# A change to a kernel

A Trainium2 kernel in raw Bass. Each change is traced through the code before it is run; then its result is given, and at the end why.

## The inputs

The reference program's inputs, by name, type and shape:

~~~text
L0_attn_resid_pre: float32 [8, 512, 256]
L0_attn_Wq: float32 [2048, 256]
L0_attn_Wk: float32 [2048, 256]
L0_attn_Wv: float32 [2048, 256]
L0_attn_Wo: float32 [256, 2048]
L0_ffn_weight: float32 [256, 256]
L0_ffn_scale: float32 [256]
L1_attn_Wq: float32 [256, 256]
L1_attn_Wk: float32 [256, 256]
L1_attn_Wv: float32 [256, 256]
L1_attn_Wo: float32 [256, 256]
L1_attn_rms_w: float32 [256]
L1_ffn_router_weight: float32 [8, 256]
L1_ffn_gate_up_proj: float32 [8, 352, 256]
L1_ffn_down_proj: float32 [8, 256, 176]
L1_ffn_sh_gate_w: float32 [704, 256]
L1_ffn_sh_up_w: float32 [704, 256]
L1_ffn_sh_down_w: float32 [256, 704]
L1_ffn_shared_gate_w: float32 [1, 256]
~~~

## The kernel

This version passes the check below. Parts that the changes do not touch are left out, as marked.

~~~python
from contextlib import ExitStack
import numpy as np
import concourse.bass as bass
from concourse import mybir
F32 = mybir.dt.float32
F32R = mybir.dt.float32r
ALU = mybir.AluOpType
ACT = mybir.ActivationFunctionType
AX = mybir.AxisListType
P = 128
D = 256
KC = D // P
S = 512
T = S // P
# ... lines 15 to 20 left out
PASSES = ((1, 0), (0, 1), (0, 0))
# ... lines 22 to 25 left out
    def sb(self, name, shape, dt=F32):
        return self.stack.enter_context(self.nc.sbuf_tensor(self.prefix + name, shape, dt))
    def ps(self, name, shape, dt=F32):
        return self.stack.enter_context(self.nc.psum_tensor(self.prefix + name, shape, dt))
    def sem(self, name):
        return self.stack.enter_context(self.nc.semaphore(self.prefix + name))
def softmax_attention(nc, x_tokens, x_t, w_heads, slopes, y_scratch):
    batches = x_tokens.shape[0] - 1
    with ExitStack() as stack:
        m = Space(nc, stack, "attention_")
        w_qk = m.sb("w_qk", [P, H0 * 2 * 2 * KC * DH], F32R)
        w_v = [m.sb(f"w_v_{x}", [P, KC, H0 * DH], F32R) for x in ("hi", "lo")]
        w_o = [m.sb(f"w_o_{x}", [P, H0 * D], F32R) for x in ("hi", "lo")]
        split_weights(nc, w_heads, w_qk, w_v, w_o)
        attend(nc, m, batches, x_tokens, x_t, slopes, y_scratch, w_qk, w_v, w_o)
def split_weights(nc, w_heads, w_qk, w_v, w_o):
    SLOTS = 4
    QK, V, O = 2 * KC * DH, KC * DH, D
    with ExitStack() as stack:
# ... lines 45 to 64 left out
        def _(act):
            for h in range(H0):
                act.wait_ge(loaded[h % SLOTS], 16 * (h // SLOTS + 1))
                for n, (dst, at, size) in enumerate(parts(h, HI)):
                    last = act.activation(dst, piece(h % SLOTS, at, size), ACT.Copy)
# ... lines 70 to 77 left out
def attend(nc, m, batches, x_tokens, x_t, slopes, y_scratch, w_qk, w_v, w_o):
    QK = 2 * KC * DH
    stage = [m.sb(f"w_stage_{s}", [P, 2, 2, KC, DH], F32R) for s in "ab"]
    xt_raw = m.sb("xt_raw", [P, KC, S])
    xt = [m.sb(f"xt_{x}", [P, KC, S], F32R) for x in ("hi", "lo")]
    y = m.sb("y_tokens", [P, T, D])
    q = [[m.sb(f"q_{s}_{x}", [P, S], F32R) for x in ("hi", "lo")] for s in "ab"]
    k = [[m.sb(f"k_{s}_{x}", [P, S], F32R) for x in ("hi", "lo")] for s in "ab"]
    v = [m.sb(f"v_{x}", [P, T, 2 * DH], F32R) for x in ("hi", "lo")]
    z = [m.sb(f"z_{x}", [P, S], F32R) for x in ("hi", "lo")]
    pt = [m.sb(f"probs_t_{x}", [P, T, S], F32R) for x in ("hi", "lo")]
# ... lines 89 to 91 left out
    distance = m.sb("distance", [P, S])
    bias = [m.sb(f"bias_{s}", [P, S]) for s in "ab"]
    slope = m.sb("slope", [P, H0])
    ident = m.sb("ident", [P, P])
    count = bias[0][:].bitcast(mybir.dt.int32)
    zeros = m.sb("zeros", [P, 2], F32R)
# ... lines 98 to 100 left out
    scores = [m.ps(f"scores_{i}", [P, S]) for i in range(2)]
    turned = [m.ps(f"turned_{i}", [P, S]) for i in range(2)]
    proj = [m.ps(f"proj_{i}", [P, S]) for i in range(2)]
    out = [m.ps(f"out_{i}", [P, 2, D]) for i in range(2)]
# ... lines 105 to 124 left out
    def _(sp):
        def weights(head):
# ... lines 127 to 133 left out
        load_stage(0, weights(0))
        load_stage(1, weights(1))
        sp.dma_start(slope[:], slopes).then_inc(consts, 16)
        sp.sem_inc(y_stored, 1)
        def step(n, next_a, next_b):
            sp.wait_ge(proj_ready, n + 2)
            load_stage(0, weights(next_a))
            sp.wait_ge(proj_ready, n + AHEAD + K_B + 1)
            load_stage(1, weights(next_b))
# ... lines 143 to 158 left out
    def _(pool):
        pool.memset(ident[:], 0.0).then_inc(consts, 1)
        pool.memset(zeros[:].bitcast(F32), 0.0).then_inc(consts, 1)
        pool.iota(count[:], pattern=[[-1, S]], base=S - P, channel_multiplier=0).then_inc(consts, 1)
        pool.wait_ge(consts, 16 + 3)
        pool.affine_select(ident[:], ident[:], compare_op=ALU.not_equal, fill=1.0, base=0,
# ... lines 165 to 167 left out
        pool.affine_select(distance[:], distance[:], compare_op=ALU.is_ge, fill=MASKED, base=S - P,
                           pattern=[[-1, S]], channel_multiplier=1).then_inc(consts, 1)
        pool.wait_ge(consts, 16 + 6)
        def head_bias(slot, head):
            s = slope[:, bass.ds(head, 1)].broadcast_to([P, S])
            pool.tensor_tensor(bias[slot][:], distance[:], s, ALU.mult).then_inc(bias_ready, HEAD_UNIT)
        def normalise(tile, slot):
            for t in range(T):
                pool.wait_ge(inverse_done, tile + t + 1)
                pool.sem_inc(pool_passed, 1)
# ... lines 178 to 195 left out
    def _(pe):
        def projection(unit, slot, which):
            for n, (a, b) in enumerate((p, c) for c in range(KC) for p in PASSES):
# ... lines 199 to 201 left out
        def values(half, col):
            for t in range(2):
                at = (2 * half + t) * P
                for n, (a, c) in enumerate((p, c) for c in range(KC) for p in PASSES):
# ... lines 206 to 209 left out
        def score_tile(slot, t):
            for n, a in enumerate(PASSES):
# ... lines 212 to 214 left out
        def turn(tile, tiles=range(T)):
            for t in tiles:
                pe.wait_ge(probs_ready, tile + t + 1)
                pe.wait_ge(turned_low, tile + t - 1 + FREE)
                for c in range(t + 1):
                    last = pe.transpose(turned[t % 2][:, c * P:(c + 1) * P],
                                        probs[:, AT[t] + c * P:AT[t] + (c + 1) * P], ident[:])
                last.then_inc(turned_ready, 1)
        def attended(unit, slot, number):
            for c in range(T):
                if unit == Z_A and c % 2 == 0:
                    pe.wait_ge(proj_low, number + AHEAD + (V_0 if c == 0 else V_1) + 1)
                for n, a in enumerate(PASSES):
                    last = pe.matmul(proj[unit % 2][:, c * P:S], v[a[0]][:, c, slot * DH:(slot + 1) * DH],
                                     pt[a[1]][:, c, c * P:S], start=(c == 0 and n == 0),
                                     stop=(c == T - 1 and n == 2))
            last.then_inc(proj_ready, 1)
        def project_out(col, tiles=range(T)):
            for t in tiles:
                for a in PASSES:
                    last = pe.matmul(out[t // 2][:, t % 2], z[a[0]][:, t * P:(t + 1) * P],
                                     w_o[a[1]][:, bass.ds(col, D)], start=False, stop=False,
                                     skip_group_check=True)
            return last
        def clear_out():
            for bank in out:
                pe.matmul(bank[:, 0, 0:2], w_qk[:, 0:P], zeros[:], start=True, stop=True,
# ... lines 242 to 255 left out
        def step(b, n, i, first_pair=False, last_pair=False):
# ... lines 257 to 287 left out
            project_out(i * (2 * D), (0, 1))
            turn(n + T, (2, 3))
            project_out(i * (2 * D), (2, 3))
# ... lines 291 to 298 left out
            last = project_out(i * (2 * D) + D)
# ... lines 300 to 307 left out
    def unit_target(number, unit):
        bank = proj[number % 2][:]
# ... lines 310 to 318 left out
    def _(act):
        def split_x(b):
            act.wait_ge(xt_in, 16 * b + 16)
            act.activation(xt[HI][:], xt_raw[:], ACT.Copy).then_inc(xt_high, 1)
        def unit_high(number, unit, before=0):
            bank, dst, scale = unit_target(number, unit)
            act.wait_ge(proj_ready, before + number + 1)
            act.activation(dst[HI], bank, ACT.Copy, scale=scale).then_inc(proj_high, 1)
# ... lines 327 to 332 left out
        def turned_to_high(tile, tiles):
            for t in tiles:
                act.wait_ge(turned_ready, tile + t + 1)
                act.activation(pt[HI][:, 0:t + 1, t * P:(t + 1) * P],
                               turned[t % 2][:, 0:WIDTH[t]].rearrange("p (c n) -> p c n", c=t + 1),
                               ACT.Copy).then_inc(turned_high, 1)
        split_x(0)
        for number, unit in enumerate((Q_A, K_A)):
            unit_high(number, unit)
# ... lines 342 to 375 left out
    def _(dve):
# ... lines 377 to 379 left out
        def unit_low(number, unit, before=0):
            bank, dst, scale = unit_target(number, unit)
            dve.wait_ge(proj_high, before + number + 1)
# ... lines 383 to 387 left out
        def clip(tile, t, first=False):
            dve.wait_ge(scores_ready, tile + t + 1)
            if not first:
# ... lines 391 to 393 left out
        def add_bias(tile, slot, t, biases):
# ... lines 395 to 397 left out
            dve.sem_inc(dve_passed, 1)
            p = probs[:, AT[t]:AT[t] + WIDTH[t]]
            c = slot * T + t
            dve.tensor_tensor_reduce(p, p, bias[slot][:, S - WIDTH[t]:S], 1.0, BIG, ALU.add, ALU.min,
# ... lines 402 to 412 left out
        def softmax(tile, slot, biases, between, first=False):
            clip(tile, 0, first)
            clip(tile, 1, first)
# ... lines 416 to 420 left out
            clip(tile, 2, first)
            clip(tile, 3, first)
# ... lines 423 to 432 left out
        dve.sem_inc(y_ready, 1)
        split_x(0)
        for number, unit in enumerate((Q_A, K_A)):
            unit_low(number, unit)
        softmax(0, 0, HEAD_UNIT, (nothing, nothing, nothing), first=True)
# ... lines 438 to 460 left out
            last.then_inc(y_ready, 1)
H1 = 16
E1 = D // H1
PAD = 32
BLOCKS = H1 * PAD // P
PER_BLOCK = H1 // BLOCKS
LN_EPS, RMS_EPS, NORM_EPS = 1e-5, 1e-5, 1e-7
MAX_NORM = 0.99
EXPERTS = 8
I_MOE, I_SHARED = 176, 704
ROWS = P // EXPERTS
# ... lines 472 to 480 stand in the diff
        m = Space(nc, stack, "block_one_")
        resident = dict(
# ... lines 483 to 494 stand in the diff
    cos, sin = m.sb("cos", [P, T, E1]), m.sb("sin", [P, T, E1])
    decay = m.sb("decay", [P, PER_BLOCK, BLOCKS * P])
    q_decay = m.sb("q_decay", [P, BLOCKS * P])
    k_decay = m.sb("k_decay", [P, H1])
    own_head = m.sb("own_head", [P, P])
    chunk_decay = m.sb("chunk_decay", [P, BLOCKS])
    spread = m.sb("spread", [P, 2, P])
    ident = m.sb("ident", [P, P])
    descending = m.sb("descending", [P, T, EXPERTS])
    power = m.sb("power", [P, 2, T])
    x1 = m.sb("x1", [P, T, D])
    x2 = m.sb("x2", [P, T, D])
    x3 = m.sb("x3", [P, T, D])
    masked = m.sb("masked_scores", [P, PER_BLOCK, BLOCKS * P])
    x1t = masked[:, 0:KC]
    total = masked[:, KC:].rearrange("p a (b d) -> p (a b) d", d=D)
    x2_squares = total
    x2t = [m.sb(f"x2t_{x}", [P, KC, S], F32R) for x in ("hi", "lo")]
    x3t = [m.sb(f"x3t_{x}", [P, KC, S], F32R) for x in ("hi", "lo")]
# ... lines 514 to 520 left out
    attn_t = qt
    attn_t_squares = kt
    ffn_scale = masked[:, 0, 0:D]
    update = masked[:, 0]
    state = m.sb("state", [P, BLOCKS, P])
    ones = m.sb("ones", [P, 1])
    stats, moments = m.sb("stats", [P, T, 6]), m.sb("moments", [P, T, 2])
    variance, inverse = m.sb("variance", [P, T]), m.sb("inverse", [P, T])
    squares = m.sb("squares", [P, T])
    norm = m.sb("norm", [P, 8, T])
    attn_variance, attn_inverse = m.sb("attn_variance", [P, T]), m.sb("attn_inverse", [P, T])
    logits = m.sb("logits", [P, T, ROUTER])
# ... lines 533 to 539 stand in the diff
    hidden_split = [[m.sb(f"hidden_{x}_{i}", [P, S], F32R) for x in ("hi", "lo")] for i in range(SLOTS)]
    BANKS = 4
    bank = [m.ps(f"bank_{i}", [P, 512]) for i in range(BANKS)]
    gate_bank, up_bank = m.ps("gate_bank", [P, S]), m.ps("up_bank", [P, S])
    out = [m.ps(f"out_{i}", [P, 2, D]) for i in range(2)]
    first_loaded, loaded = m.sem("first_loaded"), m.sem("loaded")
    ffn_scaled, consts = m.sem("ffn_scaled"), m.sem("consts")
    raw_loaded = [m.sem(f"raw_{i}_loaded") for i in range(6)]
    weights_high, weights_low = m.sem("weights_high"), m.sem("weights_low")
    bank_ready = [m.sem(f"bank_{i}_ready") for i in range(BANKS)]
    bank_taken = [m.sem(f"bank_{i}_taken") for i in range(BANKS)]
    gate_ready, gate_taken = m.sem("gate_ready"), m.sem("gate_taken")
    up_ready, up_taken = m.sem("up_ready"), m.sem("up_taken")
    y_in, result_out = m.sem("y_in"), m.sem("result_out")
    stats_done, inverse_done = m.sem("stats_done"), m.sem("inverse_done")
    x1_done, x2_done, x3_done = m.sem("x1_done"), m.sem("x2_done"), m.sem("x3_done")
    turned_x1 = m.sem("turned_x1")
    x2t_high, x2t_split, x3t_high, x3t_split = (m.sem(x) for x in ("x2t_high", "x2t_split", "x3t_high", "x3t_split"))
    scaled, squares_done, norms_done, norm_floored, tanh_done = (
        m.sem(x) for x in ("scaled", "squares_done", "norms_done", "norm_floored", "tanh_done"))
    qk_copied, v_copied, swapped_done, rotated, kd_done = (
        m.sem(x) for x in ("qk_copied", "v_copied", "swapped_done", "rotated", "kd_done"))
    qt_done, kt_done, masked_done = m.sem("qt_done"), m.sem("kt_done"), m.sem("masked_done")
# ... lines 563 to 568 stand in the diff
        m.sem(x) for x in ("tanh_gate", "product_done", "weighted", "hidden_high", "hidden_low"))
    x3_kept = m.sem("x3_kept")
    down_done, moe_done, result_ready = m.sem("down_done"), m.sem("moe_done"), m.sem("result_ready")
    front_chain, opening_chain, experts_chain = (m.sem(x) for x in ("front_chain", "opening_chain", "experts_chain"))
    pool_chain, final_chain = m.sem("pool_chain"), m.sem("final_chain")
    final_stats, final_inverse = m.sem("final_stats"), m.sem("final_inverse")
    dve_passed, pool_passed = m.sem("dve_passed"), m.sem("pool_passed")
    X1T, FFN, X2T = 0, 2, 4
    TILE = 6
    QK_, V_, QT, KT, SCORES, MIXED, UPDATE, OUT = 0, 1, 2, 3, 4, 8, 9, 10
    PER_TILE = 11
    X3T = TILE + T * PER_TILE
    USES = X3T + KC
    PER_BANK = USES // BANKS
    RESULT_FREE = 17
    assert USES % BANKS == 0
    def at(t, use):
        return TILE + t * PER_TILE + use
    def bank_of(use):
        return bank[use % BANKS]
    def wait_bank(eng, b, use):
# ... lines 590 to 602 stand in the diff
        parts = dict(L=layers, E=experts, O=opening)
        for part in ORDER:
            next(parts[part], None)
    def alone(part):
        for _ in part:
            pass
    RAW = 512
    raw = [h[:] for h in hidden] + [s[:] for s in share] + \
        [x3[:, 2 * half:2 * half + 2].rearrange("p t d -> p (t d)") for half in range(2)]
    def flat(ap):
        names = "abcd"[:len(ap.shape) - 1]
        return ap if len(names) == 1 else ap.rearrange(f"p {' '.join(names)} -> p ({' '.join(names)})")
    pieces = []
# ... lines 616 to 622 stand in the diff
        pieces.append((weights["down"][c], *[x[:, c] for x in down]))
    def raw_piece(n):
        return raw[n % len(raw)][:, 0:pieces[n][1].shape[1]]
    def between(splitting, layers):
        for _ in layers:
            for _ in range(2):
                next(splitting, None)
    first_loads = [(power, tables["power"]), (ident, tables["ident"]), (ffn_w, weights["ffn_w"]),
                   (ffn_scale, weights["ffn_scale"])]
    loads = [(wo, weights["wo"]), (rms_w, weights["rms_w"])] + \
            [(t, tables[x]) for x, t in dict(
                cos=cos, sin=sin, decay=decay, q_decay=q_decay, k_decay=k_decay, own_head=own_head,
                chunk_decay=chunk_decay, spread=spread, descending=descending).items()]
# ... lines 636 to 643 left out
    def _(sp):
# ... lines 645 to 649 left out
        for n, (src, _, _) in enumerate(pieces):
# ... lines 651 to 670 left out
    def _(pool):
# ... lines 672 to 679 left out
        def layer_inverse(stats_sem, count, chain, chain_value, signal):
            pool.wait_ge(stats_sem, count)
            pool.sem_inc(pool_passed, 1)
# ... lines 683 to 687 left out
        def layers(b):
# ... lines 689 to 700 left out
            for t in range(T):
# ... lines 702 to 722 left out
                                       ALU.add).then_inc(state_ready, 1)
                else:
                    pool.sem_inc(pool_passed, 1)
                    pool.memset(state[:], 0.0).then_inc(state_ready, 1)
                yield
                pool.wait_ge(attn_variance_done, T * b + t + 1)
                root(attn_inverse[:, t:t + 1], attn_variance[:, t:t + 1], 0).then_inc(attn_inverse_done, 1)
                if t == T - 1:
                    layer_inverse(stats_done, 3 * b + 3, pool_chain, CHAIN * b + 3, inverse_done)
                yield
            yield
# ... lines 734 to 740 stand in the diff
            for c in range(1, CHUNKS):
                yield
                weight(b, c)
                yield
                yield
            yield
            layer_inverse(final_stats, b + 1, final_chain, b + 1, final_inverse)
            yield
        def weight(b, c):
            pool.wait_ge(product_done, CHUNKS * b + c + 1)
            h = hidden[c % SLOTS][:]
            pool.tensor_tensor(h, h, share[SHARED[c]][:], ALU.mult).then_inc(weighted, 1)
        first = layers(0)
        alone(begin(first))
        pool.wait_ge(loaded, LOADED)
        alone(first)
        alone(opening(0, first=True))
        with pool.Fori(0, batches - 1) as b:
            interleave(layers(b + 1), experts(b), opening(b + 1))
        alone(experts(batches - 1))
    @block.tensor
    def _(pe):
        def transposes(b, use, src, col):
            wait_free(pe, b, use)
            for t in range(T):
                last = pe.transpose(bank_of(use)[:, t * P:(t + 1) * P], src[:, t, col:col + P], ident[:])
            last.then_inc(bank_ready[use % BANKS], 1)
        def layers(b):
# ... lines 769 to 775 left out
            for half in range(2):
                wait_free(pe, b, FFN + half)
                for t in range(2):
                    row = (2 * half + t) * P
                    for c in range(KC):
                        last = pe.matmul(bank_of(FFN + half)[:, t * D:(t + 1) * D], x1t[:, c, row:row + P],
                                         ffn_w[:, c], start=(c == 0), stop=(c == KC - 1))
# ... lines 783 to 792 left out
            for t in range(T):
                row = t * P
                for use, lo, hi in ((QK_, 0, 2 * D), (V_, 2 * D, 3 * D)):
                    wait_free(pe, b, at(t, use))
                    for n, (p, c) in enumerate((p, c) for c in range(KC) for p in PASSES):
                        last = pe.matmul(bank_of(at(t, use))[:, 0:hi - lo], x2t[p[0]][:, c, row:row + P],
                                         qkv[p[1]][:, c, lo:hi], start=(n == 0), stop=(n == 3 * KC - 1))
                    last.then_inc(bank_ready[at(t, use) % BANKS], 1)
                yield
                pe.wait_ge(rotated, T * b + t + 1)
                for use, first in ((QT, 0), (KT, H1)):
                    wait_free(pe, b, at(t, use))
                    for g in range(BLOCKS):
                        heads = qk_pad[:, first + g * PER_BLOCK:first + (g + 1) * PER_BLOCK]
                        last = pe.transpose(bank_of(at(t, use))[:, g * P:(g + 1) * P],
                                            heads.rearrange("p a b -> p (a b)"), ident[:])
                    last.then_inc(bank_ready[at(t, use) % BANKS], 1)
# ... lines 810 to 814 left out
                for g in range(BLOCKS):
                    for j in range(PER_BLOCK):
                        rows = slice(j * PAD, j * PAD + E1)
# ... lines 818 to 848 left out
                pe.wait_ge(attn_t_done, T * b + t + 1)
                for g in range(BLOCKS):
                    pe.matmul(bank_of(at(t, OUT))[:, 0:D], attn_t[:, g * P:(g + 1) * P], wo[:, g],
                              start=(g == 0), stop=(g == BLOCKS - 1))
                pe.wait_ge(attn_squared, T * b + t + 1)
                for g in range(BLOCKS):
                    last = pe.matmul(bank_of(at(t, OUT))[:, D:D + 1], attn_t_squares[:, g * P:(g + 1) * P], ones[:],
                                     start=(g == 0), stop=(g == BLOCKS - 1))
                last.then_inc(bank_ready[at(t, OUT) % BANKS], 1)
                yield
            yield
# ... lines 860 to 877 stand in the diff
                for n, p in enumerate(PASSES):
                    last = pe.matmul(out[t // 2][:, t % 2], hidden_split[c % SLOTS][p[0]][:, t * P:(t + 1) * P],
                                     down[p[1]][:, c], start=(c == 0 and n == 0 and t % 2 == 0),
                                     stop=(c == CHUNKS - 1 and n == 2), skip_group_check=True)
# ... lines 882 to 911 stand in the diff
                yield
                up(b, c)
                yield
                if c == 1:
                    pe.wait_ge(moe_done, b + 1)
                contract(b, c - 1)
                yield
            contract(b, CHUNKS - 1)
            yield
            yield
        pe.wait_ge(first_loaded, FIRST_LOADED)
        pe.wait_ge(ffn_scaled, 1)
        first = layers(0)
        alone(begin(first))
# ... lines 926 to 928 left out
        alone(first)
        pe.wait_ge(weights_low, len(pieces))
        alone(opening(0, first=True))
        with pe.Fori(0, batches - 1) as b:
            interleave(layers(b + 1), experts(b), opening(b + 1))
        alone(experts(batches - 1))
    @block.scalar
    def _(act):
        def layers(b):
# ... lines 938 to 940 left out
            act.activation(x1t[:, 0], bank_of(X1T)[:], ACT.Copy).then_inc(bank_taken[X1T % BANKS], 1)
# ... lines 942 to 953 left out
            for c in range(KC):
                wait_bank(act, b, X2T + c)
                act.activation(x2t[HI][:, c], bank_of(X2T + c)[:], ACT.Copy).then_inc(x2t_high, 1)
            yield
            for t in range(T):
                wait_bank(act, b, at(t, QK_))
                act.activation(qk[:].rearrange("p a b -> p (a b)"), bank_of(at(t, QK_))[:], ACT.Copy)\
                    .then_inc(qk_copied, 1)
                wait_bank(act, b, at(t, V_))
                act.activation(v_pad[:, :, 0:E1], bank_of(at(t, V_))[:, 0:D].rearrange("p (h e) -> p h e", h=H1),
                               ACT.Copy).then_inc(v_copied, 1)
                yield
                wait_bank(act, b, at(t, QT))
                act.activation(qt[:], bank_of(at(t, QT))[:], ACT.Copy).then_inc(qt_done, 1)
                yield
                yield
                wait_bank(act, b, at(t, MIXED))
                mixed = bank_of(at(t, MIXED))[:]
                act.activation(attn_t[:], mixed, ACT.Copy).then_inc(attn_t_done, 1)
                act.activation(attn_t_squares[:], mixed, ACT.Square).then_inc(attn_squared, 1)
                yield
                yield
            yield
            for c in range(KC):
# ... lines 978 to 1004 stand in the diff
                tanh(b, c)
                high(b, c - 1)
                yield
                yield
                if c == CHUNKS - 1:
                    high(b, c)
                yield
            yield
            yield
        def splitting(numbers):
            for n in numbers:
                act.wait_ge(raw_loaded[n % len(raw)], 16 * (n // len(raw) + 1))
                act.activation(pieces[n][1], raw_piece(n), ACT.Copy).then_inc(weights_high, 1)
# ... lines 1018 to 1020 left out
        first, later = layers(0), splitting(range(EARLY, len(pieces)))
        alone(begin(first))
        act.wait_ge(consts, 5)
        between(later, first)
        alone(later)
        act.wait_ge(weights_low, len(pieces))
        alone(opening(0, first=True))
        with act.Fori(0, batches - 1) as b:
            interleave(layers(b + 1), experts(b), opening(b + 1))
        alone(experts(batches - 1))
    @block.vector
    def _(dve):
        dve.wait_ge(first_loaded, FIRST_LOADED)
        dve.tensor_tensor(ffn_w[:], ffn_w[:], ffn_scale[:, None, :].broadcast_to([P, KC, D]), ALU.mult)\
            .then_inc(ffn_scaled, 1)
        for s in bank_taken + [gate_taken, up_taken, moe_done]:
            dve.sem_inc(s, 1)
        dve.sem_inc(result_out, RESULT_FREE)
        FRONT_LINKS, OPENING_LINKS, EXPERTS_LINKS = 26, 17, 34
        class Chain:
            def __init__(self, sem, base, links):
                self.sem, self.base, self.n, self.links = sem, base, 0, links
            def link(self, instruction):
                instruction.then_inc(self.sem, 1)
                self.n += 1
                dve.wait_ge(self.sem, self.base + self.n)
            def close(self):
                assert self.n == self.links, self.n
        def statistics(chain, src, signal, tiles=range(T)):
            for t in tiles:
                last = dve.bn_stats(stats[:, t], src[:, t])
            chain.link(last)
            dve.sem_inc(dve_passed, 1)
# ... lines 1054 to 1061 left out
        def layers(b):
            chain = Chain(front_chain, b * FRONT_LINKS, FRONT_LINKS)
            link = chain.link
# ... lines 1065 to 1074 left out
            dve.sem_inc(turned_x1, 1)
            dve.wait_ge(turned_x1, 2 * b + 1)
            dve.sem_inc(bank_taken[(X1T + 1) % BANKS], 1)
            yield
            for half in range(2):
                wait_bank(dve, b, FFN + half)
                link(dve.tensor_copy(x2[:, 2 * half:2 * half + 2],
                                     bank_of(FFN + half)[:].rearrange("p (t n) -> p t n", t=2)))
                dve.sem_inc(bank_taken[(FFN + half) % BANKS], 1)
            dve.sem_inc(scaled, 1)
            yield
            dve.wait_ge(norms_done, b + 1)
            root, floored, tanh, shrink = norm[:, 0], norm[:, 1], norm[:, 2], norm[:, 3]
# ... lines 1088 to 1090 left out
            link(dve.tensor_scalar(tmp, floored, NORM_EPS, None, ALU.add))
            link(dve.reciprocal(tmp2, tmp))
            dve.wait_ge(tanh_done, b + 1)
            link(dve.tensor_tensor(shrink, tanh, tmp2, ALU.mult))
            link(dve.tensor_tensor(tmp, shrink, root, ALU.mult))
            link(dve.tensor_scalar(tmp2, tmp, NORM_EPS, None, ALU.max))
            link(dve.reciprocal(tmp, tmp2))
            link(dve.tensor_scalar(tmp2, tmp, MAX_NORM, 1.0, ALU.mult, ALU.min))
            link(dve.tensor_tensor(factor, shrink, tmp2, ALU.mult))
# ... lines 1100 to 1102 left out
            link(last)
# ... lines 1104 to 1109 left out
            for c in range(KC):
                dve.wait_ge(x2t_high, KC * b + c + 1)
                link(dve.tensor_tensor(x2t[LO][:, c], bank_of(X2T + c)[:], x2t[HI][:, c].bitcast(F32), ALU.subtract))
                dve.sem_inc(bank_taken[(X2T + c) % BANKS], 1)
                dve.sem_inc(x2t_split, 1)
            yield
            for t in range(T):
                dve.wait_ge(qk_copied, T * b + t + 1)
                dve.sem_inc(bank_taken[at(t, QK_) % BANKS], 1)
                c = cos[:, t, None, :].broadcast_to([P, 2 * H1, E1])
                link(dve.tensor_tensor(qk_pad[:, :, 0:E1], qk[:], c, ALU.mult))
# ... lines 1121 to 1124 left out
                dve.sem_inc(bank_taken[at(t, V_) % BANKS], 1)
# ... lines 1126 to 1129 left out
                dve.sem_inc(bank_taken[at(t, KT) % BANKS], 1)
                dve.wait_ge(qt_done, T * b + t + 1)
                dve.sem_inc(bank_taken[at(t, QT) % BANKS], 1)
                yield
                dve.wait_ge(state_ready, T * b + t + 1)
                for j in range(PER_BLOCK):
# ... lines 1136 to 1139 left out
                    dve.sem_inc(bank_taken[at(t, SCORES + j) % BANKS], 1)
# ... lines 1141 to 1148 left out
                dve.sem_inc(bank_taken[at(t, UPDATE) % BANKS], 1)
                dve.wait_ge(attn_squared, T * b + t + 1)
                dve.sem_inc(bank_taken[at(t, MIXED) % BANKS], 1)
                yield
                wait_bank(dve, b, at(t, OUT))
                dve.tensor_scalar(attn_variance[:, t:t + 1], bank_of(at(t, OUT))[:, D:D + 1], 1.0 / D, RMS_EPS,
                                  ALU.mult, ALU.add).then_inc(attn_variance_done, 1)
                dve.wait_ge(attn_inverse_done, T * b + t + 1)
                link(dve.scalar_tensor_tensor(x1[:, t], bank_of(at(t, OUT))[:, 0:D], attn_inverse[:, t:t + 1],
                                              x2[:, t], ALU.mult, ALU.add))
                dve.sem_inc(bank_taken[at(t, OUT) % BANKS], 1)
# ... lines 1160 to 1166 left out
            yield
            for c in range(KC):
                dve.wait_ge(x3t_high, KC * b + c + 1)
                link(dve.tensor_tensor(x3t[LO][:, c], bank_of(X3T + c)[:], x3t[HI][:, c].bitcast(F32), ALU.subtract))
                dve.sem_inc(bank_taken[(X3T + c) % BANKS], 1)
                dve.sem_inc(x3t_split, 1)
            chain.close()
        def activated(b, c, link):
            h = hidden[c % SLOTS][:]
            dve.wait_ge(tanh_gate, CHUNKS * b + c + 1)
            link(dve.scalar_tensor_tensor(h, h, 1.0, gate_bank[:], ALU.add, ALU.mult))
# ... lines 1178 to 1184 stand in the diff
        def low(b, c):
            dve.wait_ge(hidden_high, CHUNKS * b + c + 1)
            dve.tensor_tensor(hidden_split[c % SLOTS][LO][:], hidden[c % SLOTS][:],
                              hidden_split[c % SLOTS][HI][:].bitcast(F32), ALU.subtract).then_inc(hidden_low, 1)
# ... lines 1189 to 1197 stand in the diff
            def wide(x):
                return x[:, :, None].broadcast_to([P, T, EXPERTS])
            for source, top, chosen in ((level, m1, chosen1), (rest, m2, chosen2)):
                link(dve.tensor_reduce(top, source, AX.X, ALU.max))
                if chosen is chosen2:
                    dve.tensor_tensor(gap, m1, m2, ALU.subtract).then_inc(gap_done, 1)
                link(dve.tensor_tensor(equal, source, wide(top), ALU.is_equal))
                link(dve.tensor_tensor(rank, equal, descending[:], ALU.mult))
                link(dve.tensor_reduce(first, rank, AX.X, ALU.max))
                link(dve.tensor_tensor(chosen, descending[:], wide(first), ALU.is_equal))
                if chosen is chosen1:
                    link(dve.scalar_tensor_tensor(rest, chosen, -MASKED, level, ALU.mult, ALU.add))
            dve.wait_ge(tanh_mix, b + 1)
            dve.tensor_scalar(w1, gap_tanh, 0.25, 0.25, ALU.mult, ALU.add)
            link(dve.tensor_scalar(w2, gap_tanh, -0.25, 0.25, ALU.mult, ALU.add))
            dve.tensor_tensor(equal, chosen1, wide(w1), ALU.mult)
            dve.tensor_scalar(mix[:, :, EXPERTS], gate_tanh, 0.25, 0.25, ALU.mult, ALU.add)
# ... lines 1215 to 1230 stand in the diff
            chain.close()
        def experts(b):
            chain = Chain(experts_chain, b * EXPERTS_LINKS, EXPERTS_LINKS)
            link = chain.link
            for c in range(1, CHUNKS):
                activated(b, c, link)
                low(b, c - 1)
                yield
                product(b, c, link)
                yield
                if c == CHUNKS - 1:
# ... lines 1242 to 1244 left out
            dve.wait_ge(down_done, CHUNKS * b + CHUNKS)
            dve.wait_ge(result_out, 16 * b + RESULT_FREE)
            for half in range(2):
                part = slice(2 * half, 2 * half + 2)
                last = dve.tensor_tensor(total[:, part], out[half][:], x3[:, part], ALU.add)
            link(last)
            dve.sem_inc(moe_done, 1)
# ... lines 1252 to 1257 left out
        def splitting(numbers):
            for n in numbers:
                _, high, low_part = pieces[n]
# ... lines 1261 to 1264 left out
        first, later = layers(0), splitting(range(EARLY, len(pieces)))
        alone(begin(first))
        dve.wait_ge(loaded, LOADED)
        for g in range(BLOCKS):
            last = dve.tensor_scalar(wo[:, g], wo[:, g], rms_w[:, g:g + 1], None, ALU.mult)
        last.then_inc(consts, 1)
        dve.wait_ge(consts, 5)
        between(later, first)
        alone(later)
        alone(opening(0, first=True))
        with dve.Fori(0, batches - 1) as b:
            interleave(layers(b + 1), experts(b), opening(b + 1))
        alone(experts(batches - 1))
def two_block_kernel(nc, x_tokens, x_t, w_heads, slopes, *rest):
    result = rest[-1]
    weights = dict(zip(WEIGHTS, rest))
    tables = dict(zip(TABLES, rest[len(WEIGHTS):]))
    batches = result.shape[0]
# ... lines 1283 to 1289 stand in the diff
    return [2.0 ** (-8.0 * (h + 1) / heads) for h in range(heads)]
def shape_tables():
    f32 = np.float32
    slopes = np.array(alibi_slopes(H1), f32)
    r = np.exp(-slopes)
    freq = (f32(1.0 / 1024.0) ** np.linspace(0.0, 1.0, E1 // 4, dtype=f32)).astype(f32)
    freq = np.concatenate([freq, np.zeros(E1 // 4, f32)])
    theta = np.arange(S, dtype=f32)[:, None] * freq[None, :]
    cos = np.concatenate([np.cos(theta)] * 2, axis=1)
    sin = np.concatenate([np.sin(theta), -np.sin(theta)], axis=1)
    def tiles(a):
        return a.reshape(T, P, -1).transpose(1, 0, 2)
    i = np.arange(P, dtype=f32)
    diff = i[None, :] - i[:, None]
    by_head = np.where(diff >= 0, r[:, None, None] ** np.maximum(diff, 0), 0)
    decay = by_head.reshape(BLOCKS, PER_BLOCK, P, P).transpose(2, 1, 0, 3).reshape(P, PER_BLOCK, BLOCKS * P)
    row = np.arange(P)
    own = (row[:, None] // PAD == row[None, :] // PAD) & ((row % PAD < E1)[:, None] & (row % PAD < E1)[None, :])
    row_r = np.repeat(r.reshape(BLOCKS, PER_BLOCK), PAD, axis=1).T
    spread = np.zeros((P, 2, P), f32)
    for e in range(EXPERTS):
        spread[e, 0, e * ROWS:(e + 1) * ROWS] = 1.0
    spread[EXPERTS, 1] = 1.0
    tables = dict(
        cos=tiles(cos), sin=tiles(sin), decay=decay,
        q_decay=(row_r[:, :, None] ** (i[None, None, :] + 1)).reshape(P, BLOCKS * P),
        k_decay=r[None, :] ** (P - 1 - i[:, None]),
        own_head=own, chunk_decay=row_r ** f32(P),
        spread=spread, ident=np.eye(P),
        descending=np.broadcast_to(EXPERTS - np.arange(EXPERTS), (P, T, EXPERTS)),
        power=np.broadcast_to(np.array([-0.5, 0.5])[None, :, None], (P, 2, T)))
    return [np.ascontiguousarray(tables[x], dtype=f32) for x in TABLES]
def by_row(a):
    return a.reshape(KC, P, -1).transpose(1, 0, 2)
def by_head(a):
    padded = np.zeros((H1, PAD, a.shape[1]), a.dtype)
    padded[:, :E1] = a.reshape(H1, E1, -1)
    return padded.reshape(BLOCKS, P, -1).transpose(1, 0, 2)
# ... lines 1328 to 1343 stand in the diff
def kernel(**inputs):
    import concourse.bacc as bacc
    from concourse.bass_utils import run_bass_kernel_spmd
    a = {k: np.asarray(v) for k, v in inputs.items()}
# ... lines 1348 to 1357 stand in the diff
        pack_attention(*(a["L0_attn_" + n] for n in ("Wq", "Wk", "Wv", "Wo"))),
# ... lines 1359 to 1365 stand in the diff
        by_head(a["L1_attn_rms_w"][:, None])[:, :, 0],
    ] + shape_tables()
    names = ["x_tokens", "x_t", "w_heads", "slopes", *WEIGHTS, *TABLES]
    arrays = {f"in_{n}": np.ascontiguousarray(v) for n, v in zip(names, arrays)}
    nc = bacc.Bacc("TRN2", target_bir_lowering=False, num_devices=1)
    args = [nc.dram_tensor(n, v.shape, F32, kind="ExternalInput").ap() for n, v in arrays.items()]
    result = nc.dram_tensor("out_result", (batches, S, D), F32, kind="ExternalOutput").ap()
    two_block_kernel(nc, *args, result)
    run = run_bass_kernel_spmd(nc, [arrays], core_ids=[0])
    return run.results[0]["out_result"]
~~~

## The check

Each version is built for the chip and then run in the instruction-level simulator with its race detector on. The run must end, and the outputs must be finite and agree with the reference within bounds. A version can fail by a data race, a semaphore race, a deadlock, NaN or inf, wrong values, a read of memory that it has not written, or a refusal by the build. The simulator fills memory that was never written with NaN and refuses most reads of bytes that still belong to an earlier tile. The race detector takes semaphore waits and drains, with what follows from them, as order. Queue order serves between TensorE's matmuls and transposes, except in the row-tile case below; on another engine it does not order a compute instruction's write after an earlier compute instruction's read, whatever the distance. It also counts as data races, when nothing orders them, two engines on one PSUM bank and 32-partition quadrant, reads included; two matmuls from different row tiles of one tiling mode into one bank and quadrant; and two Pool instructions in which different Q7 cores both read or both write the same 16 partitions, the cores being counted from each operand's start partition. A wait on an engine's compute instruction covers its earlier compute instructions. Most reads of SBUF or PSUM bytes last written under another tensor's name are refused, padding included.

## Change 1, to the kernel above

~~~diff
--- before.py
+++ after.py
@@ -472,9 +472,12 @@
 E_CHUNKS = I_MOE // ROWS
 S_CHUNKS = -(-I_SHARED // P)
 CHUNKS = E_CHUNKS + S_CHUNKS
-SHARED = [c % 3 == 2 or c == CHUNKS - 1 for c in range(CHUNKS)]
+SHARED = [c % 3 == 0 for c in range(CHUNKS)]
 assert sum(SHARED) == S_CHUNKS
-ROUTER = 10
+REST = I_SHARED % P
+ROUTER = EXPERTS + 1
+LOGIT_ROWS = slice(REST, REST + 32)
+assert REST % 32 == 0 and REST + 32 <= P
 GU = 2 * KC * P
 def block_one(nc, y_scratch, weights, tables, result):
     with ExitStack() as stack:
@@ -483,12 +486,11 @@
             gate_up=[m.sb(f"gate_up_{x}", [P, CHUNKS, 2, KC, P], F32R) for x in ("hi", "lo")],
             down=[m.sb(f"down_{x}", [P, CHUNKS, D], F32R) for x in ("hi", "lo")],
             qkv=[m.sb(f"qkv_{x}", [P, KC, 3 * D], F32R) for x in ("hi", "lo")],
-            router=[m.sb(f"router_{x}", [P, KC, ROUTER], F32R) for x in ("hi", "lo")],
         )
         block_one_layers(nc, m, y_scratch, weights, tables, resident, result)
 def block_one_layers(nc, m, y_scratch, weights, tables, resident, result):
     batches = result.shape[0]
-    gate_up, down, qkv, router = (resident[x] for x in ("gate_up", "down", "qkv", "router"))
+    gate_up, down, qkv = (resident[x] for x in ("gate_up", "down", "qkv"))
     ffn_w = m.sb("ffn_w", [P, KC, D])
     wo = m.sb("wo", [P, BLOCKS, D])
     rms_w = m.sb("rms_w", [P, BLOCKS])
@@ -533,7 +535,8 @@
     pick = m.sb("pick", [P, 5, T, EXPERTS])
     best = m.sb("best", [P, 8, T])
     mix = m.sb("mix", [P, T, EXPERTS + 1])
-    mix_t = m.sb("mix_t", [EXPERTS + 1, S])
+    transposed = m.sb("transposed", [P, S])
+    mix_t, logits_t = transposed[0:EXPERTS + 1], transposed[LOGIT_ROWS]
     share = [m.sb(f"share_{x}", [P, S]) for x in ("experts", "shared")]
     SLOTS = 2
     hidden = [m.sb(f"hidden_{i}", [P, S]) for i in range(SLOTS)]
@@ -563,6 +566,7 @@
     state_ready, state_faded, update_done = m.sem("state_ready"), m.sem("state_faded"), m.sem("update_done")
     decayed_done, attn_t_done, attn_squared, attn_variance_done, attn_inverse_done = (
         m.sem(x) for x in ("decayed_done", "attn_t_done", "attn_squared", "attn_variance_done", "attn_inverse_done"))
+    logits_t_done = m.sem("logits_t_done")
     gap_done, tanh_mix, mix_done, mix_t_done, share_done = (
         m.sem(x) for x in ("gap_done", "tanh_mix", "mix_done", "mix_t_done", "share_done"))
     tanh_gate, product_done, weighted, hidden_high, hidden_low = (
@@ -590,13 +594,14 @@
         eng.wait_ge(bank_ready[use % BANKS], b * PER_BANK + (use // BANKS + 1))
     def wait_free(eng, b, use):
         eng.wait_ge(bank_taken[use % BANKS], b * PER_BANK + (use // BANKS + 1))
-    GATE_LOGITS, GATE_SHARE, UP_MIX, UP_SHARE = 0, 2, 1, 2
-    MOE_USES = CHUNKS + 2
+    GATE_SHARE = 1
+    UP_LOGITS, UP_MIX, UP_SHARE = 0, 2, 3
+    GATE_USES, UP_USES = CHUNKS + 1, CHUNKS + 3
     def gate_use(c):
-        return c + 2 if c else 1
+        return c + 1 if c else 0
     def up_use(c):
-        return c + 2 if c else 0
-    ORDER = "LEELEELEELEEELEELEELEELEELEELEELELEELLELEELELEELELEELEELELELLEELEELEELELEELELEOOEOOEOE"
+        return c + 3 if c else 1
+    ORDER = "LEELEELEELEEELEELEELEELEELEELEELELEELLELEELELEELELEELEELELELLEELEELEELELEELELEOEOOOEOE"
     STEPS = dict(L=30, E=3 * CHUNKS, O=5)
     assert all(ORDER.count(part) == n for part, n in STEPS.items())
     def interleave(layers, experts, opening):
@@ -616,7 +621,6 @@
     for c in range(KC):
         for lo, hi in ((0, 2 * D), (2 * D, 3 * D)):
             pieces.append((weights["qkv"][:, c, lo:hi], *[x[:, c, lo:hi] for x in qkv]))
-    pieces.append((flat(weights["router"]), *[flat(x[:]) for x in router]))
     EARLY = len(pieces)
     for c in range(CHUNKS):
         pieces.append((flat(weights["gate_up"][c]), *[flat(x[:, c]) for x in gate_up]))
@@ -734,7 +738,7 @@
         def opening(b, first=False):
             for _ in range(4):
                 yield
-            pool.wait_ge(gate_taken, MOE_USES * b + GATE_SHARE + 2)
+            pool.wait_ge(gate_taken, GATE_USES * b + GATE_SHARE + 2)
             pool.wait_ge(share_done, b + 1)
             weight(b, 0)
         def experts(b):
@@ -860,18 +864,18 @@
             pe.wait_ge(x3_done, b + 1)
             for c in range(KC):
                 transposes(b, X3T + c, x2, c * P)
-        def free(b, taken, use):
-            pe.wait_ge(taken, MOE_USES * b + use + 1)
+        def free(taken, number):
+            pe.wait_ge(taken, number + 1)
         def expand(b, c, which, target, use, taken, ready):
-            free(b, taken, use)
+            free(taken, use)
             for n, (p, k) in enumerate((p, k) for k in range(KC) for p in PASSES):
                 last = pe.matmul(target[:], gate_up[p[0]][:, c, which, k], x3t[p[1]][:, k],
                                  start=(n == 0), stop=(n == 3 * KC - 1))
             last.then_inc(ready, 1)
         def gate(b, c):
-            expand(b, c, 0, gate_bank, gate_use(c), gate_taken, gate_ready)
+            expand(b, c, 0, gate_bank, GATE_USES * b + gate_use(c), gate_taken, gate_ready)
         def up(b, c):
-            expand(b, c, 1, up_bank, up_use(c), up_taken, up_ready)
+            expand(b, c, 1, up_bank, UP_USES * b + up_use(c), up_taken, up_ready)
         def contract(b, c):
             pe.wait_ge(hidden_low, CHUNKS * b + c + 1)
             for t in range(T):
@@ -882,30 +886,29 @@
             last.then_inc(down_done, 1)
         def opening(b, first=False):
             pe.wait_ge(x3t_split, 2 * b + 2)
-            free(b, gate_taken, GATE_LOGITS)
+            gate(b, 0)
+            yield
+            pe.wait_ge(logits_t_done, b + 1)
+            free(up_taken, UP_USES * b + UP_LOGITS)
             for t in range(T):
-                for n, (p, c) in enumerate((p, c) for c in range(KC) for p in PASSES):
-                    last = pe.matmul(gate_bank[:, t * ROUTER:(t + 1) * ROUTER],
-                                     x3t[p[0]][:, c, t * P:(t + 1) * P], router[p[1]][:, c],
-                                     start=(n == 0), stop=(n == 3 * KC - 1))
-            last.then_inc(gate_ready, 1)
-            yield
-            gate(b, 0)
+                last = pe.matmul(up_bank[:, t * ROUTER:(t + 1) * ROUTER], logits_t[:, t * P:(t + 1) * P],
+                                 ident[LOGIT_ROWS, REST:REST + ROUTER], start=True, stop=True)
+            last.then_inc(up_ready, 1)
             yield
             up(b, 0)
             yield
             pe.wait_ge(mix_done, b + 1)
-            free(b, up_taken, UP_MIX)
+            free(up_taken, UP_USES * b + UP_MIX)
             for t in range(T):
                 last = pe.matmul(up_bank[0:EXPERTS + 1, t * P:(t + 1) * P], mix[:, t], ident[:],
                                  start=True, stop=True)
             last.then_inc(up_ready, 1)
             yield
             pe.wait_ge(mix_t_done, b + 1)
-            free(b, gate_taken, GATE_SHARE)
-            pe.matmul(gate_bank[:], spread[0:EXPERTS + 1, 0], mix_t[:], start=True, stop=True).then_inc(gate_ready, 1)
-            free(b, up_taken, UP_SHARE)
-            pe.matmul(up_bank[:], spread[0:EXPERTS + 1, 1], mix_t[:], start=True, stop=True).then_inc(up_ready, 1)
+            free(gate_taken, GATE_USES * b + GATE_SHARE)
+            pe.matmul(gate_bank[:], spread[0:EXPERTS + 1, 0], mix_t, start=True, stop=True).then_inc(gate_ready, 1)
+            free(up_taken, UP_USES * b + UP_SHARE)
+            pe.matmul(up_bank[:], spread[0:EXPERTS + 1, 1], mix_t, start=True, stop=True).then_inc(up_ready, 1)
         def experts(b):
             for c in range(1, CHUNKS):
                 gate(b, c)
@@ -978,27 +981,27 @@
                 wait_bank(act, b, X3T + c)
                 act.activation(x3t[HI][:, c], bank_of(X3T + c)[:], ACT.Copy).then_inc(x3t_high, 1)
         def tanh(b, c):
-            act.wait_ge(gate_ready, MOE_USES * b + gate_use(c) + 1)
+            act.wait_ge(gate_ready, GATE_USES * b + gate_use(c) + 1)
             act.activation(hidden[c % SLOTS][:], gate_bank[:], ACT.Tanh, scale=0.5).then_inc(tanh_gate, 1)
         def high(b, c):
             act.wait_ge(weighted, CHUNKS * b + c + 1)
             act.activation(hidden_split[c % SLOTS][HI][:], hidden[c % SLOTS][:], ACT.Copy)\
                 .then_inc(hidden_high, 1)
         def opening(b, first=False):
+            if not first:
+                act.wait_ge(hidden_low, CHUNKS * b)
+            tanh(b, 0)
+            yield
             act.wait_ge(gap_done, b + 1)
             act.activation(best[:, 4], best[:, 3], ACT.Tanh, scale=0.5)
             act.activation(best[:, 5], logits[:, :, EXPERTS], ACT.Tanh, scale=0.5).then_inc(tanh_mix, 1)
             yield
-            if not first:
-                act.wait_ge(hidden_low, CHUNKS * b)
-            tanh(b, 0)
-            yield
             act.wait_ge(x3_done, b + 1)
             act.wait_ge(moe_done, b + 1)
             act.activation(x3[:], x2[:], ACT.Copy).then_inc(x3_kept, 1)
             yield
             yield
-            act.wait_ge(gate_ready, MOE_USES * b + GATE_SHARE + 1)
+            act.wait_ge(gate_ready, GATE_USES * b + GATE_SHARE + 1)
             act.activation(share[0][:], gate_bank[:], ACT.Copy).then_inc(gate_taken, 1)
         def experts(b):
             for c in range(1, CHUNKS):
@@ -1178,7 +1181,7 @@
             dve.sem_inc(gate_taken, 1)
         def product(b, c, link):
             h = hidden[c % SLOTS][:]
-            dve.wait_ge(up_ready, MOE_USES * b + up_use(c) + 1)
+            dve.wait_ge(up_ready, UP_USES * b + up_use(c) + 1)
             link(dve.tensor_tensor(h, up_bank[:], h, ALU.mult))
             dve.sem_inc(up_taken, 1)
             dve.sem_inc(product_done, 1)
@@ -1189,9 +1192,13 @@
         def opening(b, first=False):
             chain = Chain(opening_chain, b * OPENING_LINKS, OPENING_LINKS)
             link = chain.link
-            dve.wait_ge(gate_ready, MOE_USES * b + GATE_LOGITS + 1)
-            link(dve.tensor_copy(logits[:].rearrange("p t n -> p (t n)"), gate_bank[:, 0:T * ROUTER]))
-            dve.sem_inc(gate_taken, 1)
+            dve.wait_ge(gate_ready, GATE_USES * b + 1)
+            dve.tensor_copy(logits_t, gate_bank[LOGIT_ROWS]).then_inc(logits_t_done, 1)
+            activated(b, 0, link)
+            yield
+            dve.wait_ge(up_ready, UP_USES * b + UP_LOGITS + 1)
+            link(dve.tensor_copy(logits[:].rearrange("p t n -> p (t n)"), up_bank[:, 0:T * ROUTER]))
+            dve.sem_inc(up_taken, 1)
             level = logits[:, :, 0:EXPERTS]
             equal, rank, chosen1, rest, chosen2 = (pick[:, i] for i in range(5))
             m1, m2, first, gap, gap_tanh, gate_tanh, w1, w2 = (best[:, i] for i in range(8))
@@ -1215,16 +1222,14 @@
             link(dve.tensor_tensor(rank, chosen2, wide(w2), ALU.mult))
             dve.tensor_tensor(mix[:, :, 0:EXPERTS], equal, rank, ALU.add).then_inc(mix_done, 1)
             yield
-            activated(b, 0, link)
-            yield
             product(b, 0, link)
             yield
-            dve.wait_ge(up_ready, MOE_USES * b + UP_MIX + 1)
-            dve.tensor_copy(mix_t[:], up_bank[0:EXPERTS + 1, :]).then_inc(mix_t_done, 1)
+            dve.wait_ge(up_ready, UP_USES * b + UP_MIX + 1)
+            dve.tensor_copy(mix_t, up_bank[0:EXPERTS + 1, :]).then_inc(mix_t_done, 1)
             dve.wait_ge(mix_t_done, b + 1)
             dve.sem_inc(up_taken, 1)
             yield
-            dve.wait_ge(up_ready, MOE_USES * b + UP_SHARE + 1)
+            dve.wait_ge(up_ready, UP_USES * b + UP_SHARE + 1)
             link(dve.tensor_copy(share[1][:], up_bank[:]))
             dve.sem_inc(up_taken, 1)
             dve.sem_inc(share_done, 1)
@@ -1283,7 +1288,7 @@
     y_scratch = nc.dram_tensor("y_scratch", (batches, S, D), F32, kind="Internal").ap()
     softmax_attention(nc, x_tokens, x_t, w_heads, slopes, y_scratch)
     block_one(nc, y_scratch, weights, tables, result)
-WEIGHTS = ("gate_up", "down", "qkv", "router", "ffn_w", "ffn_scale", "wo", "rms_w")
+WEIGHTS = ("gate_up", "down", "qkv", "ffn_w", "ffn_scale", "wo", "rms_w")
 TABLES = ("cos", "sin", "decay", "q_decay", "k_decay", "own_head", "chunk_decay", "spread", "ident",
           "descending", "power")
 def alibi_slopes(heads):
@@ -1328,16 +1333,17 @@
 def pack_attention(Wq, Wk, Wv, Wo):
     qkv = [w.reshape(H0, DH, KC, P).transpose(0, 3, 2, 1).reshape(H0, P, KC * DH) for w in (Wq, Wk, Wv)]
     return np.concatenate(qkv + [Wo.reshape(D, H0, DH).transpose(1, 2, 0)], axis=2)
-def pack_experts(gate_up_proj, down_proj, sh_gate_w, sh_up_w, sh_down_w):
-    def chunks(experts, shared):
+EXPERT_WEIGHTS = ("gate_up_proj", "down_proj", "sh_gate_w", "sh_up_w", "sh_down_w", "router_weight",
+                  "shared_gate_w")
+def pack_experts(gate_up_proj, down_proj, sh_gate_w, sh_up_w, sh_down_w, router_weight, shared_gate_w):
+    def chunks(experts, shared, after=()):
         n = shared.shape[1]
-        e = experts.reshape(EXPERTS, E_CHUNKS, ROWS, n).transpose(1, 0, 2, 3).reshape(E_CHUNKS, P, n)
-        s = np.zeros((S_CHUNKS * P, n), shared.dtype)
-        s[:I_SHARED] = shared
-        s = iter(s.reshape(S_CHUNKS, P, n))
-        e = iter(e)
+        e = iter(experts.reshape(EXPERTS, E_CHUNKS, ROWS, n).transpose(1, 0, 2, 3).reshape(E_CHUNKS, P, n))
+        last = np.concatenate([shared[-REST:], *after])
+        last = np.concatenate([last, np.zeros((P - len(last), n), shared.dtype)])
+        s = iter([last, *shared[:-REST].reshape(-1, P, n)])
         return np.stack([next(s if x else e) for x in SHARED])
-    gate = chunks(gate_up_proj[:, :I_MOE], sh_gate_w)
+    gate = chunks(gate_up_proj[:, :I_MOE], sh_gate_w, (router_weight, shared_gate_w))
     up = chunks(gate_up_proj[:, I_MOE:], sh_up_w)
     both = np.stack([gate, up], axis=1).reshape(CHUNKS, 2, P, KC, P)
     return both.transpose(0, 4, 1, 3, 2), chunks(down_proj.transpose(0, 2, 1), sh_down_w.T)
@@ -1348,10 +1354,7 @@
     x = a["L0_attn_resid_pre"]
     batches = x.shape[0]
     padded = np.concatenate([x, x[:1]])
-    gate_up, down = pack_experts(*(a["L1_ffn_" + n] for n in
-                                   ("gate_up_proj", "down_proj", "sh_gate_w", "sh_up_w", "sh_down_w")))
-    router = np.concatenate([a["L1_ffn_router_weight"].T, a["L1_ffn_shared_gate_w"].T,
-                             np.zeros((D, 1), np.float32)], axis=1)
+    gate_up, down = pack_experts(*(a["L1_ffn_" + n] for n in EXPERT_WEIGHTS))
     arrays = [
         padded,
         padded.reshape(batches + 1, S, KC, P).transpose(0, 3, 2, 1),
@@ -1359,7 +1362,6 @@
         np.broadcast_to(np.array(alibi_slopes(H0), np.float32), (P, H0)),
         gate_up, down,
         by_row(np.concatenate([a["L1_attn_Wq"], a["L1_attn_Wk"], a["L1_attn_Wv"]], axis=1)),
-        by_row(router),
         by_row(a["L0_ffn_weight"]),
         np.broadcast_to(a["L0_ffn_scale"], (P, D)),
         by_head(a["L1_attn_Wo"]),
~~~

### Trace

1. Hunks, in order.
- Constants: shared chunks move to c = 0, 3, ..., 15; `REST`, `ROUTER = 9`, `LOGIT_ROWS` and an assert are new.
- Resident `router` tiles are dropped.
- `transposed` [128, 512] holds `mix_t` (partitions 0 to 8) and `logits_t` (`LOGIT_ROWS`).
- New semaphore `logits_t_done`.
- Use counts split into `GATE_USES`, `UP_USES`; `ORDER` changes.
- The router piece leaves `pieces`, so `EARLY` falls by one.
- Pool opening waits on `gate_taken` with `GATE_USES`.
- PE `free`/`expand` take absolute numbers; PE opening runs gate 0, a logit turn into `up_bank`, up 0, mix, shares.
- ACT opening runs `tanh(b, 0)` first.
- DVE opening copies `gate_bank[LOGIT_ROWS]` to `logits_t`, then `activated`, then logits from `up_bank`.
- Host: `WEIGHTS`, `pack_experts`, `arrays` lose the router, whose rows go into gate chunk 0.

2. Constants. `ROWS` = 16, `E_CHUNKS` = 11, `S_CHUNKS` = ceil(704/128) = 6, `CHUNKS` = 17. `c % 3 == 0` over 0 to 16 gives six values, so the assert holds. `REST` = 704 − 640 = 64; `LOGIT_ROWS` = 64:96; 64 % 32 = 0 and 96 ≤ 128. `GATE_USES` = 18, `UP_USES` = 20.

3. `ORDER` counts. The old string, which passes its assert, has `EEL` then `LEELL` where the new has `ELE`, `ELEELL`. Aligned: common prefix `LEELEELEELEEELEELEELEELEELEELE`; old continues `ELELEELL`, new `ELELEELELL` is tested letter by letter: old after the prefix is `ELELEELLELEELE...`, new is `ELELEELLELEELE...` once the prefixes are lined up: old `...EELEELELEELLELEELELE...`, new `...EELEELELEELLELEELELE...`. The middles agree. The tails are old `OOEOOEOE` and new `OEOOOEOE`: five O and three E in both. The counts are kept and the assert holds.

4. Packing. `last` = 64 shared rows, 8 router rows, 1 shared-gate row, 55 zero rows. Chunk 0 is shared and takes `last`. Up and down chunks have zeros on rows 64 to 127, so those hidden rows contribute 0. Gate output partitions 64 to 72 hold the nine logits, 73 to 95 hold zeros. The turn `logits_t[:, t*P:(t+1)*P]` (K = 32, partitions 64 to 95) against `ident[64:96, 64:73]` selects rows 64 to 72 into nine columns. Both operands start at partition 64. The column order router, then shared gate, matches `logits[:, :, EXPERTS]`. Values are consistent.

5. Gate counts, b = 0. `gate_taken` starts at 1. Gate 0 is use 0, waits ≥ 1; `activated(0, 0)` raises it to 2; the share is use 1, waits ≥ 2; ACT's share copy raises it to 3; Pool waits 0 + 1 + 2 = 3; gate 1 is use 2, waits 3; gate 16 is use 17, waits 18, and ends at 19 = 18·1 + 1 for the next gate 0. The sequence closes.

6. Up counts, b = 0. Logits use 0 (wait 1), up 0 use 1 (wait 2), mix use 2 (wait 3), share use 3 (wait 4), up 1 use 4, up 16 use 19. DVE increments in the order logits copy, `product(0)`, `mix_t` copy, share copy, matching. b = 1 starts at 21 = 20 + 1. Opening links: activated 1, logits copy 1, routing unchanged, product 1, share 1: the same set, so 17 stands.

7. The new copy and ACT on `gate_bank`. After gate 0 of b = 0, `gate_ready` = 1. ACT: `act.wait_ge(gate_ready, GATE_USES * b + gate_use(c) + 1)` is ≥ 1, then `act.activation(hidden[c % SLOTS][:], gate_bank[:], ACT.Tanh, scale=0.5)` reads all 128 partitions, all four quadrants. DVE: `dve.wait_ge(gate_ready, GATE_USES * b + 1)` is also ≥ 1, then `dve.tensor_copy(logits_t, gate_bank[LOGIT_ROWS])` reads partitions 64 to 95, quadrant 2, of the same bank.

8. Does anything put one read after the other? The DVE wait on `tanh_gate` stands inside `activated`, which comes after the copy, so it orders the `scalar_tensor_tensor` and what follows, not the copy. ACT's opening holds no wait on `logits_t_done`; for b = 0 `first=True` skips even `hidden_low`, and that semaphore is raised by DVE's earlier `low`, before the copy. The earlier waits of ACT (`weights_low`, `consts`) come from instructions that precede the copy. Both opening functions of ACT and DVE are printed at this point in the diff, so no hidden line intervenes between the wait and the read. The two reads are released by the same increment of `gate_ready`. The Trainium skill, page "PSUM — Partial Sum Buffer", states that a ScalarE read with a VectorE read on one bank and quadrant collides, and the check counts it, reads included. This is a race, in the first `opening(0, first=True)` and every later one.

9. In the old code the DVE logits copy read `gate_bank` alone as use 0, and gate 0 was held behind its `gate_taken`; the change merged the two uses and lost that exclusion.

10. Release of `gate_bank` after the copy. `link(scalar_tensor_tensor)` waits for a later DVE instruction, which covers the copy, before `dve.sem_inc(gate_taken, 1)`. PE's share matmul is therefore ordered after it.

11. `logits_t` reuse. PE reads it after `pe.wait_ge(logits_t_done, b + 1)`. The write of b + 1 follows DVE waits on `up_ready` of batch b, which cover PE's turn. `mix_t` lies on other partitions of the same tensor name; all 32 rows of `logits_t` are written before the read.

12. Row tiles on `up_bank`. The logit turn uses row tile 64 and the share matmul row tile 0; between any two uses stands `free(up_taken, ...)`, behind a DVE read that waited on `up_ready`. Ordered. The four turns use disjoint columns 0:9 to 27:36 with `start=True, stop=True`, with no accumulation to lose. The operands are plain `F32`; the Trainium skill does not say whether nine columns needs care there, and the kernel's `[:, D:D + 1]` fp32 matmul shows an odd width building.

13. Deadlock, b = 0. PE gate 0; ACT tanh; DVE copy, activated; PE turn; DVE logits, gap; ACT tanh of gap; DVE mix; PE up 0 after `up_taken` 2; product; mix; shares. No cycle. In the loop each engine's first O step falls after the E step that covers chunk 16's gate use in the same position as before; part of the DVE expert tail (lines 1242 to 1244) is left out, so that is not followed further.

14. Space. `mix_t` already reserved 2048 bytes per partition; `router` frees 160 bytes. No growth. `EARLY` and the raw slot numbering follow `len(pieces)`; the SP lines are left out.

15. Weighing. Counts, packing and values close. The build shows no printed cause for refusal. The unordered ACT and DVE reads of quadrant 2 of `gate_bank` in steps 7 and 8 have no order on any schedule and arise in the first opening, ahead of any loop issue. The forecast is a data race by PSUM bank conflict.

Verdict before the run: it fails with a data race (chance of passing: 4 in 100).

### Result

The version failed with a data race.

~~~text
PsumBankConflict: PSUM bank conflict (core 0): Activation READ(block_one_gate_bank) and the earlier DVE READ(block_one_gate_bank) both use PSUM bank 4, partitions 64-95, and nothing orders them: the earlier instruction is DVE instruction #3305 and engine Activation is only synchronized with DVE instructions through #3304.
Prior Instruction I-4997 : DVE TensorCopy wait:S[block_one_gate_ready]>=1 out=[dt.float32@block_one_transposed_set+32768:[[512, 32], [1, 512]]] in=[dt.float32@block_one_gate_bank_set+32768:[[512, 32], [1, 512]]]  update:S[block_one_logits_t_done]++1
Current Instruction I-4303 : ACT Activation wait:S[block_one_gate_ready]>=1 out=[dt.float32@block_one_hidden_0_set:[[512, 128], [1, 512]]] in=[dt.float32@block_one_gate_bank_set:[[512, 128], [1, 512]], 0, 0.5, 0] func=ActivationFunctionType.Tanh  update:S[block_one_tanh_gate]++1
~~~

## Trying a fix

Steps 7 and 8 found it: DVE instruction #3305, I-4997, copies partitions 64-95 of `gate_bank`, and Activation I-4303, the `Tanh`, reads them knowing DVE only through #3304. Both wait only for `gate_ready` ≥ 1. ACT must wait for `logits_t_done` first.

~~~diff
--- before.py
+++ after.py
@@ -991,4 +991,5 @@
             if not first:
                 act.wait_ge(hidden_low, CHUNKS * b)
+            act.wait_ge(logits_t_done, b + 1)
             tanh(b, 0)
             yield
~~~

The copy raises `logits_t_done` to b + 1, so `Tanh` now follows it. DVE copies before its own wait on `tanh_gate`, so no cycle forms. That wait also puts the next copy's increment after ACT's wait. In the loop both engines reach the first O after the 48th E, as does PE. No count or tile changes. The remaining risk is a fault elsewhere in the opening that the race hid, or in a left-out line. Chance of passing: 86 in 100.

The patched version passed the check.

The run confirms that one wait orders the two reads in the simulator; the patched version was not run on a chip. The patch cures the fault and keeps the whole change. "ACT must wait for `logits_t_done` first" is too strong: a copy placed after DVE's wait on `tanh_gate` would be ordered too.

## Why change 1 failed

The rule is in the check, for two engines on one bank and quadrant when nothing orders them, reads included; the Trainium skill, page "PSUM — Partial Sum Buffer", has two engines on one bank and quadrant at the same time collide, reads included. Before the change the logits were a separate use of `gate_bank`, and `gate(b, 0)` waited for the `gate_taken` increment after DVE's linked copy. On a chip, overlapping reads end with status 1004 and mostly wrong data, by that page (not run here).

The trace in hindsight. Steps 7 and 8 decided it, naming the pair of reads, the quadrant and the first opening. Step 1 misreads one host hunk: `WEIGHTS` and `arrays` lose the router, but `pack_experts` gains it, as `router_weight` and `shared_gate_w`; step 4 packs it correctly.

Step 3 concluded correctly but garbled its alignment, opening with a difference that does not exist: the strings differ only in the tail, old `OOEOOEOE`, new `OEOOOEOE`. Step 13's claim about the loop's first O step was not counted there. The strings bear it out, with 48 E steps before the first O in both. Steps 13 and 14 also stopped at left-out DVE and SP lines.

The build accepted the asserts and the nine-column matmul doubted in step 12. The patched version, which adds one wait, passed with the counts, packing and loop order of the change as they stood, so the simulator found no second fault.

To carry over. When a change lets one matmul result in PSUM serve two readers, list every engine released by that ready count, and check that readers on different engines sharing a bank and quadrant are chained by a wait placed before the later read.
